# A change to a kernel

A Trainium2 kernel in raw Bass. Each change is traced through the code before it is run; then its result is given, and at the end why.

## The kernel

This version passes the check below. Parts that the changes do not touch are left out, as marked.

~~~python
from contextlib import ExitStack
import concourse.bass as bass
from concourse import mybir
F32 = mybir.dt.float32
BF16 = mybir.dt.bfloat16
ALU = mybir.AluOpType
ACT = mybir.ActivationFunctionType
AX = mybir.AxisListType.X
P = 128
H = 64
PH = 2 * H
Q32 = 32
BANK = 512
PW = 256
PB = PW // P
NQ = P // Q32
EPS = 1e-5
RAW = 4
TURNED = 2
DMA = 16
def resnorm_chebyshev(nc, x, adj, W_u, diag_u, par_u, W_i, diag_i, par_i, gamma, beta, weight, bias, out):
    N = adj.shape[0]
    NU = diag_u.shape[0]
    NB = N // P
    NG = N // BANK
    NJ = N // PW
    GB = BANK // P
    NS = NG // 2
    SB = 2 * GB
    UB = NU // P
    assert x.shape[1] == H and N % (2 * BANK) == 0 and NU % P == 0 and NG % 2 == 0 and NJ % 2 == 0
    assert (2 * NG) % RAW == 0 and (2 * NG) % TURNED == 0
    with ExitStack() as ctx:
        def sb(name, shape, dt=F32):
            return ctx.enter_context(nc.sbuf_tensor(name, shape, dt))
        def sem(name):
            return ctx.enter_context(nc.semaphore(name))
        panel_size = NB * PW
        shared = sb("shared", [P, 2 * panel_size + NB * H + 2 * PB * BANK])
        panels = [shared[:, k * panel_size:(k + 1) * panel_size].rearrange("p (b c) -> p b c", c=PW)
                  for k in range(2)]
        at = 2 * panel_size
# ... lines 43 to 45 left out
                     for cc in range(PB)]
        sums1 = shared[:, 0:N]
        sums2 = shared[:, N:2 * N]
        p_turned = shared[0:H, 2 * N + NB * H:2 * N + NB * H + BANK]
        r_start = shared[:, 2 * N:2 * N + NB * H].rearrange("p (k f) -> p k f", f=H)
        terms = sb("terms", [P, NB, 3 * H])
        xq = sb("xq", [P, NB, H])
        raw = sb("raw", [P, RAW, GB * BANK])
        turned = sb("turned", [P, TURNED, GB * BANK])
        ident = sb("ident", [P, P])
        both = sb("both", [P, H])
        zeros = sb("zeros", [P, BANK], BF16)
        t_sum = sb("t_sum", [P, PW])
        t_cols = sb("t_cols", [P, 2, PB * H])
        scratch = sb("scratch", [P, 4, BANK])
        squares = sb("squares", [P, BANK])
        stats = sb("stats", [P, 8, 2 * GB])
        wu = sb("wu", [H, H])
        wi = sb("wi", [H, H])
        par = sb("par", [H, 4])
        scales = sb("scales", [H, 2])
        diag_rows = sb("diag_rows", [NB, P])
        diag = sb("diag", [P, NB])
        w = sb("w", [P, 4, H])
        w_sums1 = sb("w_sums1", [P, H])
        w_sums2 = sb("w_sums2", [P, H])
        w_sums3 = sb("w_sums3", [P, H])
        w_p = sb("w_p", [H, H])
        rows = sb("rows", [P, 3, H])
        banks = [ctx.enter_context(nc.psum_tensor(f"bank{i}", [P, BANK], F32)) for i in range(8)]
        h_bank = banks[0:NS]
        t_bank = banks[5]
        turn_bank = banks[6:8]
        sum_bank = banks[6:8]
        back_bank = banks[5]
        pt_bank = banks[4]
        out_bank = banks[2:4]
        consts_loaded = sem("consts_loaded")
        x_loaded = sem("x_loaded")
        xq_loaded = sem("xq_loaded")
        xq_made = sem("xq_made")
        late_loaded = sem("late_loaded")
        zeroed = sem("zeroed")
        ident_made = sem("ident_made")
        diag_turned = sem("diag_turned")
        x_scaled = sem("x_scaled")
        x_turned = sem("x_turned")
        x_copied = sem("x_copied")
        e_product = sem("e_product")
        e_made = sem("e_made")
# ... lines 96 to 103 left out
        t_ready = sem("t_ready")
# ... lines 105 to 109 left out
        pool_step = sem("pool_step")
        var_made = sem("var_made")
        root_made = sem("root_made")
        raw_loaded = [sem(f"raw_loaded{k}") for k in range(RAW)]
        tile_turned = sem("tile_turned")
        tile_used = sem("tile_used")
        row_copied = sem("row_copied")
# ... lines 117 to 119 left out
        weights_made = sem("weights_made")
        pt_turned = sem("pt_turned")
        pt_copied = sem("pt_copied")
        out_summed = sem("out_summed")
        out_taken = sem("out_taken")
        out_made = sem("out_made")
        out_stored = [sem(f"out_stored{k}") for k in range(2)]
        SEGS = [NS - 1 - k for k in range(NS)]
        DOWN = [NG - 1 - k for k in range(NG)]
        sweep2 = [(g, c) for g in DOWN for c in [*range(NG - 1, g + 1, -1), g, *([g + 1] if g + 1 < NG else [])]]
        sweep3 = [(g, c) for g in DOWN for c in range(g, -1, -1)]
        T2 = NG * NG
        late_tiles = sweep2 + sweep3
        row_end = {n: (n + 1) * NG for n in range(NG)}
        for n in range(NG, 3 * NG):
            row_end[n] = row_end[n - 1] + (n - NG + 1 if n < 2 * NG else 3 * NG - n)
        PAIR = 2 * NG
        ROWS1, ROWS2 = NG, 2 * NG
        def by_chunk(a, width):
            return a.rearrange("p (k f) -> p k f", f=width)
        def wide(a, count):
            return a.rearrange("p (k o) -> p k o", o=1).to_broadcast([P, count, H])
        def quarter(a, g, q):
            return a[BANK * g + P * q:BANK * g + P * (q + 1), :].rearrange("(c j) f -> j c f", j=Q32)
        def chunk_order(a):
            return a.rearrange("p (q c j) -> p c q j", q=NQ, j=Q32)
        def split(a):
            return a.rearrange("p (c q j) -> p c q j", q=NQ, j=Q32)
        block = ctx.enter_context(nc.Block())
        @block.sync
        def _(sp):
            sp.dma_start(diag_rows[0:UB, :], diag_u.rearrange("(b p) -> b p", p=P)).then_inc(consts_loaded, DMA)
            sp.dma_start(diag_rows[UB:NB, :], diag_i.rearrange("(b p) -> b p", p=P)).then_inc(consts_loaded, DMA)
            sp.dma_start(e[:, :, :], x.rearrange("(b p) f -> p b f", p=P)).then_inc(x_loaded, DMA)
            sp.dma_start(wu[:, :], W_u).then_inc(consts_loaded, DMA)
            sp.dma_start(wi[:, :], W_i).then_inc(consts_loaded, DMA)
            for k, a in enumerate((par_u, par_i)):
                sp.dma_start(par[:, 2 * k:2 * k + 2], a.rearrange("(o n) -> o n", o=1).to_broadcast([H, 2]))\
                    .then_inc(consts_loaded, DMA)
            seg_rows = adj.rearrange("(s b p) c -> s p b c", p=P, b=SB)
            with sp.Fori(1, NJ // 2 + 1) as pair:
                end = sp.snap(pair * (2 * PW))
                for slot in range(2):
                    for k, s in enumerate(SEGS):
                        sp.wait_ge(seg_done, pair * (2 * NS) + ((slot - 2) * NS + k + 1))
                        sp.dma_start(panels[slot][:, s * SB:(s + 1) * SB, :],
                                     seg_rows[s][:, :, bass.ds(end + (slot - 2) * PW, PW)])\
                            .then_inc(seg_loaded[slot][s], DMA)
            block_rows = adj.rearrange("(b i) c -> i b c", i=Q32)
            def load_tile(slot, t, first_block, column):
                sp.wait_ge(tile_turned, t + 1)
                for q in reversed(range(NQ)):
                    sp.dma_start(raw[Q32 * q:Q32 * (q + 1), slot, :].rearrange("p (b c) -> p b c", c=P),
                                 block_rows[:, bass.ds(first_block, BANK // Q32), column + P * q:column + P * (q + 1)])\
                        .then_inc(raw_loaded[slot], DMA)
            with sp.Fori(0, NG // 2) as two:
                for n in range(PAIR):
                    load_tile(n % RAW, two * PAIR + n, (two * 2 + n // NG) * (BANK // Q32), DOWN[n % NG] * BANK)
            for n, (g, c) in enumerate(late_tiles):
                load_tile((T2 + n) % RAW, T2 + n, g * (BANK // Q32), c * BANK)
        @block.gpsimd
        def _(pool):
            nc.gpsimd.memset(ident[:, :], 0.0).then_inc(pool_step, 1)
            nc.gpsimd.memset(both[:, :], 0.0).then_inc(pool_step, 1)
            pool.wait_ge(pool_step, 2)
            nc.gpsimd.affine_select(out=ident[:, :], in_=ident[:, :], compare_op=ALU.not_equal, fill=1.0,
                                    base=0, pattern=[[-1, P]], channel_multiplier=1).then_inc(ident_made, 1)
            nc.gpsimd.affine_select(out=both[:, :], in_=both[:, :], compare_op=ALU.not_equal, fill=1.0,
                                    base=0, pattern=[[-1, H]], channel_multiplier=1).then_inc(pool_step, 1)
            pool.wait_ge(pool_step, 3)
            nc.gpsimd.affine_select(out=both[:, :], in_=both[:, :], compare_op=ALU.not_equal, fill=1.0,
                                    base=-H, pattern=[[-1, H]], channel_multiplier=1).then_inc(ident_made, 1)
            for k, a in enumerate((gamma, beta, bias)):
                pool.dma_start(rows[:, k, :], a.rearrange("(o f) -> o f", o=1).to_broadcast([P, H]))\
                    .then_inc(late_loaded, DMA)
            for k in range(2):
                pool.dma_start(w[H * k:H * (k + 1), :, :], weight.rearrange("k i o -> i k o"))\
                    .then_inc(late_loaded, DMA)
            for g in range(NG):
                for q in range(NQ):
                    pool.dma_start(xq[Q32 * q:Q32 * (q + 1), g * GB:(g + 1) * GB, :], quarter(x, g, q))\
                        .then_inc(xq_loaded, DMA)
            nc.gpsimd.memset(zeros[:, :], 0.0).then_inc(zeroed, 1)
            nc.gpsimd.memset(terms[:, :, H:3 * H], 0.0).then_inc(zeroed, 1)
            pool.wait_ge(late_loaded, DMA * 5)
            pool.wait_ge(xq_loaded, DMA * NG * NQ)
            nc.gpsimd.tensor_tensor(out=xq[:, :, :], in0=xq[:, :, :], in1=xq[:, :, :], op=ALU.add)\
                .then_inc(pool_step, 1)
            pool.wait_ge(pool_step, 4)
            nc.gpsimd.tensor_tensor(out=xq[:, :, :], in0=xq[:, :, :],
                                    in1=rows[:, 1:2, :].to_broadcast([P, NB, H]), op=ALU.add).then_inc(xq_made, 1)
            for n, g in enumerate(DOWN):
                pool.wait_ge(out_made, n + 1)
                for q in range(NQ):
                    pool.dma_start(quarter(out, g, q), by_chunk(scratch[Q32 * q:Q32 * (q + 1), 2 + n % 2, 0:GB * H], H))\
                        .then_inc(out_stored[n % 2], DMA)
            for k in range(2):
                pool.wait_ge(out_stored[k], DMA * NQ * (NG // 2))
        @block.vector
        def _(dve):
            steps = [0]
            def chain(instruction):
                steps[0] += 1
                instruction.then_inc(dve_step, 1)
                dve.wait_ge(dve_step, steps[0])
            roots = [0]
            def center(y, sq, count):
                s1, s2, inv = (stats[:, i, 0:count] for i in range(3))
                roots[0] += 1
                chain(nc.vector.tensor_reduce(out=s1, in_=y, axis=AX, op=ALU.add))
                chain(nc.vector.tensor_scalar(s1, s1, 1.0 / H, None, ALU.mult))
                chain(nc.vector.tensor_tensor(y, y, wide(s1, count), ALU.subtract))
                chain(nc.vector.tensor_tensor(sq, y, y, ALU.mult))
                chain(nc.vector.tensor_reduce(out=s2, in_=sq, axis=AX, op=ALU.add))
                nc.vector.tensor_scalar(s2, s2, 1.0 / H, EPS, ALU.mult, ALU.add).then_inc(var_made, 1)
                dve.wait_ge(root_made, roots[0])
                chain(nc.vector.reciprocal(inv, stats[:, 3, 0:count]))
                return wide(inv, count)
            dve.sem_inc(tile_turned, RAW)
            dve.wait_ge(consts_loaded, DMA * 6)
            chain(nc.vector.tensor_tensor(scales[:, 0:1], par[:, 0:1], par[:, 1:2], ALU.mult))
            chain(nc.vector.tensor_tensor(scales[:, 1:2], par[:, 2:3], par[:, 3:4], ALU.mult))
            chain(nc.vector.tensor_scalar(wu[:, :], wu[:, :], scales[:, 0:1], None, ALU.mult))
            chain(nc.vector.tensor_scalar(wi[:, :], wi[:, :], scales[:, 1:2], None, ALU.mult))
            dve.wait_ge(diag_turned, 1)
            chain(nc.vector.tensor_copy(diag[:, :], t_bank[:, 0:NB]))
            dve.wait_ge(x_loaded, DMA)
            for g in DOWN:
                b = slice(g * GB, (g + 1) * GB)
                nc.vector.tensor_tensor(terms[:, b, 0:H], e[:, b, :], wide(diag[:, b], GB), ALU.mult)\
                    .then_inc(x_scaled, 1)
            for n, g in enumerate(DOWN):
                b = slice(g * GB, (g + 1) * GB)
                dve.wait_ge(e_product, n + 1)
                nc.vector.tensor_tensor(e[:, b, :], by_chunk(banks[n % 2][:, 0:GB * H], H), e[:, b, :], ALU.add)\
                    .then_inc(e_made, 1)
            dve.sem_inc(at_copied[1], 1)
            with dve.Fori(0, NJ - 1) as j:
# ... lines 258 to 265 left out
            nc.vector.tensor_tensor(w_p[:, :], w[lo, 0, :], w[lo, 2, :], ALU.subtract).then_inc(weights_made, 1)
            nc.vector.tensor_tensor(w_sums1[lo, :], w[lo, 1, :], w[lo, 3, :], ALU.subtract).then_inc(weights_made, 1)
            nc.vector.tensor_scalar(w_sums1[hi, :], w[hi, 2, :], 2.0, None, ALU.mult).then_inc(weights_made, 1)
            nc.vector.tensor_scalar(w_sums2[lo, :], w[lo, 2, :], 2.0, None, ALU.mult).then_inc(weights_made, 1)
            nc.vector.tensor_scalar(w_sums2[hi, :], w[hi, 3, :], 2.0, None, ALU.mult).then_inc(weights_made, 1)
            nc.vector.tensor_scalar(w_sums3[:, :], w[:, 3, :], 2.0, None, ALU.mult).then_inc(weights_made, 1)
            def turn_tile(t, slot, place, loads):
                dve.wait_ge(raw_loaded[slot], loads)
                dve.wait_ge(tile_used, t + 1)
                nc.vector.transpose(turned[:, place, :].rearrange("p (c b i) -> p b c i", c=GB, i=Q32),
                                    raw[:, slot, :].rearrange("p (b c i) -> p b c i", c=GB, i=Q32))\
                    .then_inc(tile_turned, 1)
            turn_tile(0, 0, 0, DMA * NQ)
            turn_tile(1, 1, 1, DMA * NQ)
            dve.wait_ge(xq_made, 1)
            for n, s in enumerate(SEGS):
                y, sq = by_chunk(scratch[:, 2 + n % 2, :], H), by_chunk(squares[:, :], H)
                k = slice(2 * s * GB, 2 * (s + 1) * GB)
                dve.wait_ge(y_copied, n + 1)
                chain(nc.vector.tensor_tensor(y, y, center(y, sq, 2 * GB), ALU.mult))
                chain(nc.vector.tensor_tensor(y, y, rows[:, 0:1, :].to_broadcast([P, 2 * GB, H]), ALU.mult))
                chain(nc.vector.tensor_tensor(y, y, xq[:, k, :], ALU.add))
                nc.vector.tensor_tensor(terms[:, k, 0:H], y, center(y, sq, 2 * GB), ALU.mult).then_inc(normed, 1)
                for t in {NS - 3: (2, 3), NS - 2: (4, 5), NS - 1: range(6, NG)}.get(n, ()):
                    turn_tile(t, t % RAW, t % TURNED, DMA * NQ * (t // RAW + 1))
            def write_q(n, chunks):
                dve.wait_ge(row_back, n + 1)
                got = by_chunk(back_bank[:, :], PH)
                nc.vector.tensor_copy(terms[:, chunks, H:2 * H], got[:, :, 0:H])
                nc.vector.scalar_tensor_tensor(out=r_start[:, chunks, :], in0=got[:, :, H:PH], scalar=2.0,
                                               in1=terms[:, chunks, 0:H], op0=ALU.mult, op1=ALU.subtract)\
                    .then_inc(row_written, 1)
            def write_r(n, g):
                dve.wait_ge(row_back, n + 1)
                k = slice(g * GB, (g + 1) * GB)
                nc.vector.scalar_tensor_tensor(out=terms[:, k, 2 * H:3 * H], in0=by_chunk(back_bank[:, 0:GB * H], H),
                                               scalar=2.0, in1=r_start[:, k, :], op0=ALU.mult, op1=ALU.add)\
                    .then_inc(row_written, 1)
            def sweep1_tiles(two, i_from, i_to):
                for i in range(i_from, i_to):
                    turn_tile(two * PAIR + i, i % RAW, i % TURNED,
                              two * (DMA * NQ * PAIR // RAW) + DMA * NQ * (i // RAW + 1))
            sweep1_tiles(0, NG, NG + 2)
            write_q(0, slice(0, GB))
            sweep1_tiles(0, NG + 2, PAIR)
# ... lines 311 to 314 left out
                    write_q(row, bass.ds(row * GB, GB))
                    sweep1_tiles(two, r * NG + 2, (r + 1) * NG)
            def late_tile(n):
                turn_tile(T2 + n, (T2 + n) % RAW, (T2 + n) % TURNED, DMA * NQ * ((T2 + n) // RAW + 1))
            def finish(n, g):
                y, sq = by_chunk(scratch[:, 2 + n % 2, 0:GB * H], H), by_chunk(squares[:, 0:GB * H], H)
                k = slice(g * GB, (g + 1) * GB)
                if n >= 2:
                    dve.wait_ge(out_stored[n % 2], DMA * NQ * (n // 2))
                dve.wait_ge(out_summed, n + 1)
                nc.vector.tensor_tensor(y, by_chunk(out_bank[n % 2][:, 0:GB * H], H), terms[:, k, 0:H], ALU.add)\
                    .then_inc(out_taken, 1)
                dve.wait_ge(out_taken, n + 1)
                chain(nc.vector.tensor_tensor(y, y, rows[:, 2:3, :].to_broadcast([P, GB, H]), ALU.add))
                nc.vector.tensor_tensor(y, y, center(y, sq, GB), ALU.mult).then_inc(out_made, 1)
            n = 0
            for i, g in enumerate(DOWN):
# ... lines 332 to 338 left out
            for i, g in enumerate(DOWN):
                for k in range(g + 1):
                    late_tile(n)
                    n += 1
                    if i == 0 and k == 1:
                        write_r(ROWS2 - 1, DOWN[-1])
                    if i > 0 and k == min(1, g):
                        finish(i - 1, DOWN[i - 1])
            finish(NG - 1, DOWN[-1])
        @block.scalar
        def _(act):
            for n in range(NG):
                act.wait_ge(x_turned, n + 1)
                if n >= 2:
                    act.wait_ge(e_product, n - 1)
                nc.scalar.copy(scratch[0:H, n % 2, :], turn_bank[n % 2][0:H, :]).then_inc(x_copied, 1)
            act.sem_inc(at_copied[0], 1)
            def copy_turned(gg, cc, n):
                act.wait_ge(at_made[gg], n + 1)
                act.wait_ge(at_used[gg], n + 1)
                nc.scalar.copy(at_turned[cc][gg], turn_bank[gg][:, :]).then_inc(at_copied[gg], 1)
            def keep_t(slot, j):
# ... lines 361 to 364 left out
            def layer0_panel(slot, j):
                for u in range(NS * PB):
                    copy_turned(0, u % PB, (j - 1) * (NS * PB) + u)
                keep_t(slot, j)
# ... lines 369 to 373 left out
            def take_h(n, s):
                for gg in range(2):
                    act.wait_ge(at_used[gg], PB + (NJ - 1) * (NS * PB) + (n + 1) * PB)
                nc.scalar.copy(split(scratch[:, n % 2, :]), chunk_order(h_bank[s][:, :])).then_inc(h_copied, 1)
# ... lines 378 to 383 left out
            def root(n, count):
                act.wait_ge(var_made, n + 1)
                nc.scalar.activation(stats[:, 3, 0:count], stats[:, 1, 0:count], ACT.Sqrt).then_inc(root_made, 1)
# ... lines 387 to 399 left out
            def take_row(n, parity, tiles, kept):
                act.wait_ge(tile_used, TURNED + tiles)
                nc.scalar.copy(split(scratch[:, parity, :]), chunk_order(sum_bank[parity][:, :])).then_inc(row_copied, 1)
                if kept is not None:
                    act.wait_ge(row_copied, n + 1)
                    nc.scalar.copy(kept, scratch[:, parity, :]).then_inc(row_kept, 1)
# ... lines 406 to 409 left out
                    take_row(two * 2 + r, r, (two * 2 + r + 1) * NG, sums1[:, bass.ds((two * 2 + r) * BANK, BANK)])
            for i, g in enumerate(DOWN):
                take_row(ROWS1 + i, i % 2, row_end[ROWS1 + i], sums2[:, g * BANK:(g + 1) * BANK])
            for i, g in enumerate(DOWN):
                if i >= 1:
                    root(2 * NS + i - 1, GB)
                take_row(ROWS2 + i, i % 2, row_end[ROWS2 + i], None)
                act.wait_ge(pt_turned, i + 1)
                if i >= 1:
                    act.wait_ge(out_summed, i)
                nc.scalar.copy(p_turned, pt_bank[0:H, :]).then_inc(pt_copied, 1)
            root(2 * NS + NG - 1, GB)
        @block.tensor
        def _(pe):
            pe.sem_inc(seg_done, 2 * NS)
            pe.sem_inc(at_used[0], PB)
            pe.sem_inc(at_used[1], PB)
            pe.sem_inc(tile_used, TURNED)
            pe.wait_ge(ident_made, 2)
            pe.wait_ge(consts_loaded, DMA * 6)
            nc.tensor.transpose(t_bank[:, 0:NB], diag_rows[:, :], ident[0:NB, 0:NB]).then_inc(diag_turned, 1)
            def turn_x(n, g):
                pe.wait_ge(x_scaled, n + 1)
                if n >= 2:
                    pe.wait_ge(x_copied, n - 1)
                for c in range(GB):
                    last = nc.tensor.transpose(turn_bank[n % 2][0:H, c * P:(c + 1) * P],
                                               terms[:, g * GB + c, 0:H], ident[:, :])
                last.then_inc(x_turned, 1)
            def multiply_x(n, g):
                pe.wait_ge(x_copied, n + 1)
                if n >= 2:
                    pe.wait_ge(e_made, n - 1)
                for c in range(GB):
                    W = wu if g * GB + c < UB else wi
                    last = nc.tensor.matmul(banks[n % 2][:, c * H:(c + 1) * H], scratch[0:H, n % 2, c * P:(c + 1) * P],
                                            W[:, :], start=True, stop=True)
                last.then_inc(e_product, 1)
            turn_x(0, DOWN[0])
            for n, g in enumerate(DOWN):
                if n + 1 < NG:
                    turn_x(n + 1, DOWN[n + 1])
                multiply_x(n, g)
            pe.wait_ge(e_made, NG)
            def add_t(slot, k, half, half_count, signal=None):
                s = SEGS[k]
                last = None
                for b in range(half * SB // half_count, (half + 1) * SB // half_count):
                    odd = b % 2
                    if last and signal:
                        last.then_inc(signal, 1)
                        signal = None
                    last = nc.tensor.matmul(t_bank[H * odd:H * (odd + 1), 0:PW], e[:, s * SB + b, :],
                                            panels[slot][:, s * SB + b, :], start=(k == 0 and b < 2),
                                            stop=(k == NS - 1 and b >= SB - 2))
                return last
# ... lines 466 to 474 left out
            def add_h(slot, k, cc, n, stop):
                for gg in range(2):
                    pe.wait_ge(at_copied[gg], n + 2)
                    last = nc.tensor.matmul(h_bank[SEGS[k]][H * gg:H * (gg + 1), :], t_cols[:, slot, cc * H:(cc + 1) * H],
                                            at_turned[cc][gg], start=False, stop=stop, skip_group_check=True)
                    last.then_inc(at_used[gg], 1)
            def combine_t(j):
                pe.wait_ge(t_copied, j + 1)
                for cc in range(PB):
                    last = nc.tensor.matmul(t_bank[:, PW + cc * H:PW + (cc + 1) * H], t_sum[:, cc * P:(cc + 1) * P],
                                            both[:, :], start=True, stop=True)
                last.then_inc(t_combined, 1)
# ... lines 487 to 500 left out
                add_h(1 - slot, *units[-1], n, False)
                combine_t(j)
            for k in range(NS):
                pe.wait_ge(seg_loaded[0][SEGS[k]], DMA)
                last = add_t(0, k, 0, 1)
            last.then_inc(t_summed, 1)
            pe.wait_ge(zeroed, 1)
            for s in SEGS:
                nc.tensor.matmul(h_bank[s][:, :], zeros[:, 0:P], zeros[:, :], start=True, stop=False,
# ... lines 510 to 531 left out
            def add_tile(t, place, c, parity, first, last_tile, columns, middle=None):
                pe.wait_ge(tile_turned, t + 1 + RAW)
                for i in range(GB):
                    if i == GB // 2 and middle:
                        middle()
                    last = nc.tensor.matmul(sum_bank[parity][:, :], terms[:, c * GB + i, columns],
                                            turned[:, place, i * BANK:(i + 1) * BANK],
                                            start=(first and i == 0), stop=(last_tile and i == GB - 1))
                last.then_inc(tile_used, 1)
            def add_tile_halves(t, place, c, parity, first, last_tile, middle=None):
                pe.wait_ge(tile_turned, t + 1 + RAW)
                for i in range(GB):
                    if i == GB // 2 and middle:
                        middle()
                    odd = i % 2
                    last = nc.tensor.matmul(sum_bank[parity][H * odd:H * (odd + 1), :],
                                            terms[:, c * GB + i, 2 * H:3 * H],
                                            turned[:, place, i * BANK:(i + 1) * BANK],
                                            start=(first and i < 2), stop=(last_tile and i >= GB - 2))
                last.then_inc(tile_used, 1)
            def turn_row(n, parity, width):
                pe.wait_ge(row_copied, n + 1)
                for c in range(GB):
                    last = nc.tensor.transpose(back_bank[:, c * width:(c + 1) * width],
                                               scratch[0:width, parity, c * P:(c + 1) * P], ident[0:width, 0:width])
                last.then_inc(row_back, 1)
# ... lines 558 to 573 left out
            for i, g in enumerate(DOWN):
# ... lines 575 to 578 left out
                for k, c in enumerate(mine):
                    if k == len(mine) - 1:
                        pe.wait_ge(row_written, before + 1)
                    middle = (lambda: turn_row(before, 1 - i % 2, H)) if k == 0 and i > 0 else None
                    add_tile(t, t % TURNED, c, i % 2, k == 0, k == len(mine) - 1, slice(H, 3 * H), middle)
                    t += 1
            def turn_p(i, g):
                for c in range(GB):
                    last = nc.tensor.transpose(pt_bank[0:H, c * P:(c + 1) * P], terms[:, g * GB + c, 0:H], ident[:, :])
                last.then_inc(pt_turned, 1)
            def output(i, g):
                pe.wait_ge(row_copied, ROWS2 + i + 1)
                pe.wait_ge(row_kept, ROWS2)
                pe.wait_ge(weights_made, 6)
                pe.wait_ge(pt_copied, i + 1)
                if i >= 2:
                    pe.wait_ge(out_taken, i - 1)
                for c in range(GB):
                    o = out_bank[i % 2][:, c * H:(c + 1) * H]
                    at = slice(g * BANK + c * P, g * BANK + (c + 1) * P)
                    here = slice(c * P, (c + 1) * P)
                    nc.tensor.matmul(o, sums1[:, at], w_sums1[:, :], start=True, stop=False)
                    nc.tensor.matmul(o, sums2[:, at], w_sums2[:, :], start=False, stop=False)
                    nc.tensor.matmul(o, scratch[:, i % 2, here], w_sums3[:, :], start=False, stop=False)
                    last = nc.tensor.matmul(o, p_turned[:, here], w_p[:, :], start=False, stop=True)
                last.then_inc(out_summed, 1)
            for i, g in enumerate(DOWN):
                for k in range(g + 1):
# ... lines 607 to 611 left out
                        middle = lambda: turn_p(i - 1, DOWN[i - 1])
                    if i == 0 and k == g:
                        pe.wait_ge(row_written, ROWS2)
                    add_tile_halves(t, t % TURNED, c, i % 2, k == 0, k == g, middle)
                    t += 1
                    if k == 0 and i > 0:
                        output(i - 1, DOWN[i - 1])
            turn_p(NG - 1, DOWN[-1])
            output(NG - 1, DOWN[-1])
_INS = ["x", "adj", "L0_gnn_W_u", "L0_gnn_diag_u", "L0_gnn_par_u", "L0_gnn_W_i", "L0_gnn_diag_i", "L0_gnn_par_i",
        "L0_gnn_ln_gamma", "L0_gnn_ln_beta", "L1_gnn_weight", "L1_gnn_bias"]
def kernel(**inputs):
    import numpy as _np
    import concourse.bacc as _bacc
    from concourse.bass_utils import run_bass_kernel_spmd as _run
    nc = _bacc.Bacc("TRN2", target_bir_lowering=False, num_devices=1)
    arrays, args = {}, []
    for name in _INS:
        a = _np.ascontiguousarray(inputs[name])
        arrays[f"in_{name}"] = a
        args.append(nc.dram_tensor(f"in_{name}", a.shape, mybir.dt.from_np(a.dtype), kind="ExternalInput").ap())
    shape = inputs["x"].shape
    args.append(nc.dram_tensor("out_0", shape, F32, kind="ExternalOutput").ap())
    resnorm_chebyshev(nc, *args)
    r = _run(nc, [arrays], core_ids=[0])
    return r.results[0]["out_0"]
~~~

## The check

Each version is built for the chip and then run in the instruction-level simulator with its race detector on. The run must end, and the outputs must be finite and agree with the reference within bounds. A version can fail by a data race, a semaphore race, a deadlock, NaN or inf, wrong values, a read of memory that it has not written, or a refusal by the build. The simulator fills memory that was never written with NaN and refuses most reads of bytes that still belong to an earlier tile. The race detector takes semaphore waits and drains, with what follows from them, as order. Queue order serves between TensorE's matmuls and transposes, except in the row-tile case below; on another engine it does not order a compute instruction's write after an earlier compute instruction's read, whatever the distance. It also counts as data races, when nothing orders them, two engines on one PSUM bank and 32-partition quadrant, reads included; two matmuls from different row tiles of one tiling mode into one bank and quadrant; and two Pool instructions in which different Q7 cores both read or both write the same 16 partitions, the cores being counted from each operand's start partition. A wait on an engine's compute instruction covers its earlier compute instructions. Most reads of SBUF or PSUM bytes last written under another tensor's name are refused, padding included.

## Change 1, to the kernel above

~~~diff
--- before.py
+++ after.py
@@ -17,6 +17,8 @@
 EPS = 1e-5
 RAW = 4
 TURNED = 2
+MORE_RAW = 3
+MORE_TURNED = 2
 DMA = 16
 def resnorm_chebyshev(nc, x, adj, W_u, diag_u, par_u, W_i, diag_i, par_i, gamma, beta, weight, bias, out):
     N = adj.shape[0]
@@ -29,7 +31,7 @@
     SB = 2 * GB
     UB = NU // P
     assert x.shape[1] == H and N % (2 * BANK) == 0 and NU % P == 0 and NG % 2 == 0 and NJ % 2 == 0
-    assert (2 * NG) % RAW == 0 and (2 * NG) % TURNED == 0
+    assert (2 * NG) % RAW == 0 and (2 * NG) % TURNED == 0 and UB % 2 == 0
     with ExitStack() as ctx:
         def sb(name, shape, dt=F32):
             return ctx.enter_context(nc.sbuf_tensor(name, shape, dt))
@@ -46,12 +48,23 @@
                      for cc in range(PB)]
         sums1 = shared[:, 0:N]
         sums2 = shared[:, N:2 * N]
-        p_turned = shared[0:H, 2 * N + NB * H:2 * N + NB * H + BANK]
-        r_start = shared[:, 2 * N:2 * N + NB * H].rearrange("p (k f) -> p k f", f=H)
+        at = 2 * N
+        r_start = shared[:, at:at + NB * H].rearrange("p (k f) -> p k f", f=H)
+        at += NB * H
+        p_turned = shared[0:H, at:at + BANK]
+        at += BANK
+        o_turned = shared[:, at:at + BANK]
+        at += BANK
         terms = sb("terms", [P, NB, 3 * H])
         xq = sb("xq", [P, NB, H])
-        raw = sb("raw", [P, RAW, GB * BANK])
-        turned = sb("turned", [P, TURNED, GB * BANK])
+        tile_size = GB * BANK
+        raw_base = sb("raw", [P, RAW * tile_size])
+        turned_base = sb("turned", [P, TURNED * tile_size])
+        raw = [raw_base[:, k * tile_size:(k + 1) * tile_size] for k in range(RAW)]
+        turned = [turned_base[:, k * tile_size:(k + 1) * tile_size] for k in range(TURNED)]
+        more = [shared[:, at + k * tile_size:at + (k + 1) * tile_size] for k in range(MORE_RAW + MORE_TURNED)]
+        raw += more[:MORE_RAW]
+        turned += more[MORE_RAW:]
         ident = sb("ident", [P, P])
         both = sb("both", [P, H])
         zeros = sb("zeros", [P, BANK], BF16)
@@ -60,10 +73,9 @@
         scratch = sb("scratch", [P, 4, BANK])
         squares = sb("squares", [P, BANK])
         stats = sb("stats", [P, 8, 2 * GB])
-        wu = sb("wu", [H, H])
-        wi = sb("wi", [H, H])
-        par = sb("par", [H, 4])
-        scales = sb("scales", [H, 2])
+        w_pair = sb("w_pair", [P, 2, PH])
+        par = sb("par", [P, 4])
+        scales = sb("scales", [P, 2])
         diag_rows = sb("diag_rows", [NB, P])
         diag = sb("diag", [P, NB])
         w = sb("w", [P, 4, H])
@@ -79,7 +91,8 @@
         sum_bank = banks[6:8]
         back_bank = banks[5]
         pt_bank = banks[4]
-        out_bank = banks[2:4]
+        o_bank = banks[3]
+        out_bank = banks[1:3]
         consts_loaded = sem("consts_loaded")
         x_loaded = sem("x_loaded")
         xq_loaded = sem("xq_loaded")
@@ -110,7 +123,8 @@
         pool_step = sem("pool_step")
         var_made = sem("var_made")
         root_made = sem("root_made")
-        raw_loaded = [sem(f"raw_loaded{k}") for k in range(RAW)]
+        w_cleared = sem("w_cleared")
+        raw_loaded = [sem(f"raw_loaded{k}") for k in range(RAW + MORE_RAW)]
         tile_turned = sem("tile_turned")
         tile_used = sem("tile_used")
         row_copied = sem("row_copied")
@@ -120,6 +134,8 @@
         weights_made = sem("weights_made")
         pt_turned = sem("pt_turned")
         pt_copied = sem("pt_copied")
+        o_summed = sem("o_summed")
+        o_copied = sem("o_copied")
         out_summed = sem("out_summed")
         out_taken = sem("out_taken")
         out_made = sem("out_made")
@@ -134,6 +150,14 @@
         for n in range(NG, 3 * NG):
             row_end[n] = row_end[n - 1] + (n - NG + 1 if n < 2 * NG else 3 * NG - n)
         PAIR = 2 * NG
+        def late_slots(n):
+            found = []
+            for base, count in ((RAW, RAW + MORE_RAW), (TURNED, TURNED + MORE_TURNED)):
+                slot = n % count
+                before = T2 // base if slot < base else 0
+                last = T2 + n - count if n >= count else (T2 - base + slot if slot < base else None)
+                found += [slot, before + n // count, last]
+            return found
         ROWS1, ROWS2 = NG, 2 * NG
         def by_chunk(a, width):
             return a.rearrange("p (k f) -> p k f", f=width)
@@ -151,10 +175,13 @@
             sp.dma_start(diag_rows[0:UB, :], diag_u.rearrange("(b p) -> b p", p=P)).then_inc(consts_loaded, DMA)
             sp.dma_start(diag_rows[UB:NB, :], diag_i.rearrange("(b p) -> b p", p=P)).then_inc(consts_loaded, DMA)
             sp.dma_start(e[:, :, :], x.rearrange("(b p) f -> p b f", p=P)).then_inc(x_loaded, DMA)
-            sp.dma_start(wu[:, :], W_u).then_inc(consts_loaded, DMA)
-            sp.dma_start(wi[:, :], W_i).then_inc(consts_loaded, DMA)
+            sp.wait_ge(w_cleared, 1)
+            for k, a in enumerate((W_u, W_i)):
+                for half in range(2):
+                    rows_of = slice(H * half, H * (half + 1))
+                    sp.dma_start(w_pair[rows_of, k, rows_of], a).then_inc(consts_loaded, DMA)
             for k, a in enumerate((par_u, par_i)):
-                sp.dma_start(par[:, 2 * k:2 * k + 2], a.rearrange("(o n) -> o n", o=1).to_broadcast([H, 2]))\
+                sp.dma_start(par[:, 2 * k:2 * k + 2], a.rearrange("(o n) -> o n", o=1).to_broadcast([P, 2]))\
                     .then_inc(consts_loaded, DMA)
             seg_rows = adj.rearrange("(s b p) c -> s p b c", p=P, b=SB)
             with sp.Fori(1, NJ // 2 + 1) as pair:
@@ -166,17 +193,19 @@
                                      seg_rows[s][:, :, bass.ds(end + (slot - 2) * PW, PW)])\
                             .then_inc(seg_loaded[slot][s], DMA)
             block_rows = adj.rearrange("(b i) c -> i b c", i=Q32)
-            def load_tile(slot, t, first_block, column):
-                sp.wait_ge(tile_turned, t + 1)
+            def load_tile(slot, last, first_block, column):
+                if last is not None:
+                    sp.wait_ge(tile_turned, last + 1 + RAW)
                 for q in reversed(range(NQ)):
-                    sp.dma_start(raw[Q32 * q:Q32 * (q + 1), slot, :].rearrange("p (b c) -> p b c", c=P),
+                    sp.dma_start(raw[slot][Q32 * q:Q32 * (q + 1), :].rearrange("p (b c) -> p b c", c=P),
                                  block_rows[:, bass.ds(first_block, BANK // Q32), column + P * q:column + P * (q + 1)])\
                         .then_inc(raw_loaded[slot], DMA)
             with sp.Fori(0, NG // 2) as two:
                 for n in range(PAIR):
-                    load_tile(n % RAW, two * PAIR + n, (two * 2 + n // NG) * (BANK // Q32), DOWN[n % NG] * BANK)
+                    load_tile(n % RAW, two * PAIR + (n - RAW), (two * 2 + n // NG) * (BANK // Q32), DOWN[n % NG] * BANK)
             for n, (g, c) in enumerate(late_tiles):
-                load_tile((T2 + n) % RAW, T2 + n, g * (BANK // Q32), c * BANK)
+                slot, _, last = late_slots(n)[0:3]
+                load_tile(slot, last, g * (BANK // Q32), c * BANK)
         @block.gpsimd
         def _(pool):
             nc.gpsimd.memset(ident[:, :], 0.0).then_inc(pool_step, 1)
@@ -189,6 +218,7 @@
             pool.wait_ge(pool_step, 3)
             nc.gpsimd.affine_select(out=both[:, :], in_=both[:, :], compare_op=ALU.not_equal, fill=1.0,
                                     base=-H, pattern=[[-1, H]], channel_multiplier=1).then_inc(ident_made, 1)
+            pool.wait_ge(t_ready, 1)
             for k, a in enumerate((gamma, beta, bias)):
                 pool.dma_start(rows[:, k, :], a.rearrange("(o f) -> o f", o=1).to_broadcast([P, H]))\
                     .then_inc(late_loaded, DMA)
@@ -236,22 +266,22 @@
                 chain(nc.vector.reciprocal(inv, stats[:, 3, 0:count]))
                 return wide(inv, count)
             dve.sem_inc(tile_turned, RAW)
-            dve.wait_ge(consts_loaded, DMA * 6)
+            nc.vector.memset(w_pair[:, :, :], 0.0).then_inc(w_cleared, 1)
+            dve.wait_ge(consts_loaded, DMA * 8)
             chain(nc.vector.tensor_tensor(scales[:, 0:1], par[:, 0:1], par[:, 1:2], ALU.mult))
             chain(nc.vector.tensor_tensor(scales[:, 1:2], par[:, 2:3], par[:, 3:4], ALU.mult))
-            chain(nc.vector.tensor_scalar(wu[:, :], wu[:, :], scales[:, 0:1], None, ALU.mult))
-            chain(nc.vector.tensor_scalar(wi[:, :], wi[:, :], scales[:, 1:2], None, ALU.mult))
+            for k in range(2):
+                chain(nc.vector.tensor_scalar(w_pair[:, k, :], w_pair[:, k, :], scales[:, k:k + 1], None, ALU.mult))
             dve.wait_ge(diag_turned, 1)
             chain(nc.vector.tensor_copy(diag[:, :], t_bank[:, 0:NB]))
             dve.wait_ge(x_loaded, DMA)
-            for g in DOWN:
-                b = slice(g * GB, (g + 1) * GB)
-                nc.vector.tensor_tensor(terms[:, b, 0:H], e[:, b, :], wide(diag[:, b], GB), ALU.mult)\
-                    .then_inc(x_scaled, 1)
-            for n, g in enumerate(DOWN):
-                b = slice(g * GB, (g + 1) * GB)
+            for s in SEGS:
+                b = slice(s * SB, (s + 1) * SB)
+                nc.vector.tensor_tensor(xq[:, b, :], e[:, b, :], wide(diag[:, b], SB), ALU.mult).then_inc(x_scaled, 1)
+            for n, s in enumerate(SEGS):
+                b = slice(s * SB, (s + 1) * SB)
                 dve.wait_ge(e_product, n + 1)
-                nc.vector.tensor_tensor(e[:, b, :], by_chunk(banks[n % 2][:, 0:GB * H], H), e[:, b, :], ALU.add)\
+                nc.vector.tensor_tensor(e[:, b, :], by_chunk(banks[n % 2][:, :], H), e[:, b, :], ALU.add)\
                     .then_inc(e_made, 1)
             dve.sem_inc(at_copied[1], 1)
             with dve.Fori(0, NJ - 1) as j:
@@ -269,14 +299,15 @@
             nc.vector.tensor_scalar(w_sums2[lo, :], w[lo, 2, :], 2.0, None, ALU.mult).then_inc(weights_made, 1)
             nc.vector.tensor_scalar(w_sums2[hi, :], w[hi, 3, :], 2.0, None, ALU.mult).then_inc(weights_made, 1)
             nc.vector.tensor_scalar(w_sums3[:, :], w[:, 3, :], 2.0, None, ALU.mult).then_inc(weights_made, 1)
-            def turn_tile(t, slot, place, loads):
+            def turn_tile(slot, loads, place, last):
                 dve.wait_ge(raw_loaded[slot], loads)
-                dve.wait_ge(tile_used, t + 1)
-                nc.vector.transpose(turned[:, place, :].rearrange("p (c b i) -> p b c i", c=GB, i=Q32),
-                                    raw[:, slot, :].rearrange("p (b c i) -> p b c i", c=GB, i=Q32))\
+                if last is not None:
+                    dve.wait_ge(tile_used, last + 1 + TURNED)
+                nc.vector.transpose(turned[place].rearrange("p (c b i) -> p b c i", c=GB, i=Q32),
+                                    raw[slot].rearrange("p (b c i) -> p b c i", c=GB, i=Q32))\
                     .then_inc(tile_turned, 1)
-            turn_tile(0, 0, 0, DMA * NQ)
-            turn_tile(1, 1, 1, DMA * NQ)
+            for t in range(2):
+                turn_tile(t, DMA * NQ, t, t - TURNED)
             dve.wait_ge(xq_made, 1)
             for n, s in enumerate(SEGS):
                 y, sq = by_chunk(scratch[:, 2 + n % 2, :], H), by_chunk(squares[:, :], H)
@@ -287,7 +318,7 @@
                 chain(nc.vector.tensor_tensor(y, y, xq[:, k, :], ALU.add))
                 nc.vector.tensor_tensor(terms[:, k, 0:H], y, center(y, sq, 2 * GB), ALU.mult).then_inc(normed, 1)
                 for t in {NS - 3: (2, 3), NS - 2: (4, 5), NS - 1: range(6, NG)}.get(n, ()):
-                    turn_tile(t, t % RAW, t % TURNED, DMA * NQ * (t // RAW + 1))
+                    turn_tile(t % RAW, DMA * NQ * (t // RAW + 1), t % TURNED, t - TURNED)
             def write_q(n, chunks):
                 dve.wait_ge(row_back, n + 1)
                 got = by_chunk(back_bank[:, :], PH)
@@ -303,8 +334,8 @@
                     .then_inc(row_written, 1)
             def sweep1_tiles(two, i_from, i_to):
                 for i in range(i_from, i_to):
-                    turn_tile(two * PAIR + i, i % RAW, i % TURNED,
-                              two * (DMA * NQ * PAIR // RAW) + DMA * NQ * (i // RAW + 1))
+                    turn_tile(i % RAW, two * (DMA * NQ * PAIR // RAW) + DMA * NQ * (i // RAW + 1),
+                              i % TURNED, two * PAIR + (i - TURNED))
             sweep1_tiles(0, NG, NG + 2)
             write_q(0, slice(0, GB))
             sweep1_tiles(0, NG + 2, PAIR)
@@ -315,15 +346,17 @@
                     write_q(row, bass.ds(row * GB, GB))
                     sweep1_tiles(two, r * NG + 2, (r + 1) * NG)
             def late_tile(n):
-                turn_tile(T2 + n, (T2 + n) % RAW, (T2 + n) % TURNED, DMA * NQ * ((T2 + n) // RAW + 1))
+                slot, uses, _, place, _, last = late_slots(n)
+                turn_tile(slot, DMA * NQ * (uses + 1), place, last)
             def finish(n, g):
                 y, sq = by_chunk(scratch[:, 2 + n % 2, 0:GB * H], H), by_chunk(squares[:, 0:GB * H], H)
                 k = slice(g * GB, (g + 1) * GB)
                 if n >= 2:
                     dve.wait_ge(out_stored[n % 2], DMA * NQ * (n // 2))
                 dve.wait_ge(out_summed, n + 1)
-                nc.vector.tensor_tensor(y, by_chunk(out_bank[n % 2][:, 0:GB * H], H), terms[:, k, 0:H], ALU.add)\
-                    .then_inc(out_taken, 1)
+                halves = by_chunk(out_bank[n % 2][:, :], PH)
+                chain(nc.vector.tensor_tensor(y, halves[:, :, 0:H], terms[:, k, 0:H], ALU.add))
+                nc.vector.tensor_tensor(y, halves[:, :, H:PH], y, ALU.add).then_inc(out_taken, 1)
                 dve.wait_ge(out_taken, n + 1)
                 chain(nc.vector.tensor_tensor(y, y, rows[:, 2:3, :].to_broadcast([P, GB, H]), ALU.add))
                 nc.vector.tensor_tensor(y, y, center(y, sq, GB), ALU.mult).then_inc(out_made, 1)
@@ -342,16 +375,16 @@
                     n += 1
                     if i == 0 and k == 1:
                         write_r(ROWS2 - 1, DOWN[-1])
-                    if i > 0 and k == min(1, g):
+                    if i > 0 and k == min(3, g):
                         finish(i - 1, DOWN[i - 1])
             finish(NG - 1, DOWN[-1])
         @block.scalar
         def _(act):
-            for n in range(NG):
+            for n in range(NS):
                 act.wait_ge(x_turned, n + 1)
                 if n >= 2:
                     act.wait_ge(e_product, n - 1)
-                nc.scalar.copy(scratch[0:H, n % 2, :], turn_bank[n % 2][0:H, :]).then_inc(x_copied, 1)
+                nc.scalar.copy(scratch[:, n % 2, :], turn_bank[n % 2][:, :]).then_inc(x_copied, 1)
             act.sem_inc(at_copied[0], 1)
             def copy_turned(gg, cc, n):
                 act.wait_ge(at_made[gg], n + 1)
@@ -410,14 +443,19 @@
                     take_row(two * 2 + r, r, (two * 2 + r + 1) * NG, sums1[:, bass.ds((two * 2 + r) * BANK, BANK)])
             for i, g in enumerate(DOWN):
                 take_row(ROWS1 + i, i % 2, row_end[ROWS1 + i], sums2[:, g * BANK:(g + 1) * BANK])
+            def take_output(i):
+                act.wait_ge(pt_turned, i + 1)
+                nc.scalar.copy(p_turned, pt_bank[0:H, :]).then_inc(pt_copied, 1)
+                act.wait_ge(o_summed, i + 1)
+                nc.scalar.copy(o_turned, o_bank[:, :]).then_inc(o_copied, 1)
             for i, g in enumerate(DOWN):
                 if i >= 1:
-                    root(2 * NS + i - 1, GB)
+                    take_output(i - 1)
+                    if g > 0:
+                        root(2 * NS + i - 1, GB)
                 take_row(ROWS2 + i, i % 2, row_end[ROWS2 + i], None)
-                act.wait_ge(pt_turned, i + 1)
-                if i >= 1:
-                    act.wait_ge(out_summed, i)
-                nc.scalar.copy(p_turned, pt_bank[0:H, :]).then_inc(pt_copied, 1)
+            root(2 * NS + NG - 2, GB)
+            take_output(NG - 1)
             root(2 * NS + NG - 1, GB)
         @block.tensor
         def _(pe):
@@ -426,31 +464,31 @@
             pe.sem_inc(at_used[1], PB)
             pe.sem_inc(tile_used, TURNED)
             pe.wait_ge(ident_made, 2)
-            pe.wait_ge(consts_loaded, DMA * 6)
+            pe.wait_ge(consts_loaded, DMA * 8)
             nc.tensor.transpose(t_bank[:, 0:NB], diag_rows[:, :], ident[0:NB, 0:NB]).then_inc(diag_turned, 1)
-            def turn_x(n, g):
+            def turn_x(n, s):
                 pe.wait_ge(x_scaled, n + 1)
                 if n >= 2:
                     pe.wait_ge(x_copied, n - 1)
-                for c in range(GB):
-                    last = nc.tensor.transpose(turn_bank[n % 2][0:H, c * P:(c + 1) * P],
-                                               terms[:, g * GB + c, 0:H], ident[:, :])
+                for c in range(SB // 2):
+                    b = s * SB + 2 * c
+                    last = nc.tensor.transpose(turn_bank[n % 2][:, c * P:(c + 1) * P],
+                                               xq[:, b:b + 2, :].rearrange("p k f -> p (k f)"), ident[:, :])
                 last.then_inc(x_turned, 1)
-            def multiply_x(n, g):
+            def multiply_x(n, s):
                 pe.wait_ge(x_copied, n + 1)
                 if n >= 2:
                     pe.wait_ge(e_made, n - 1)
-                for c in range(GB):
-                    W = wu if g * GB + c < UB else wi
-                    last = nc.tensor.matmul(banks[n % 2][:, c * H:(c + 1) * H], scratch[0:H, n % 2, c * P:(c + 1) * P],
-                                            W[:, :], start=True, stop=True)
+                for c in range(SB // 2):
+                    items = int(s * SB + 2 * c >= UB)
+                    last = nc.tensor.matmul(banks[n % 2][:, c * PH:(c + 1) * PH], scratch[:, n % 2, c * P:(c + 1) * P],
+                                            w_pair[:, items, :], start=True, stop=True)
                 last.then_inc(e_product, 1)
-            turn_x(0, DOWN[0])
-            for n, g in enumerate(DOWN):
-                if n + 1 < NG:
-                    turn_x(n + 1, DOWN[n + 1])
-                multiply_x(n, g)
-            pe.wait_ge(e_made, NG)
+            turn_x(0, SEGS[0])
+            for n, s in enumerate(SEGS):
+                if n + 1 < NS:
+                    turn_x(n + 1, SEGS[n + 1])
+                multiply_x(n, s)
             def add_t(slot, k, half, half_count, signal=None):
                 s = SEGS[k]
                 last = None
@@ -501,6 +539,7 @@
                 add_h(1 - slot, *units[-1], n, False)
                 combine_t(j)
             for k in range(NS):
+                pe.wait_ge(e_made, k + 1)
                 pe.wait_ge(seg_loaded[0][SEGS[k]], DMA)
                 last = add_t(0, k, 0, 1)
             last.then_inc(t_summed, 1)
@@ -535,7 +574,7 @@
                     if i == GB // 2 and middle:
                         middle()
                     last = nc.tensor.matmul(sum_bank[parity][:, :], terms[:, c * GB + i, columns],
-                                            turned[:, place, i * BANK:(i + 1) * BANK],
+                                            turned[place][:, i * BANK:(i + 1) * BANK],
                                             start=(first and i == 0), stop=(last_tile and i == GB - 1))
                 last.then_inc(tile_used, 1)
             def add_tile_halves(t, place, c, parity, first, last_tile, middle=None):
@@ -546,7 +585,7 @@
                     odd = i % 2
                     last = nc.tensor.matmul(sum_bank[parity][H * odd:H * (odd + 1), :],
                                             terms[:, c * GB + i, 2 * H:3 * H],
-                                            turned[:, place, i * BANK:(i + 1) * BANK],
+                                            turned[place][:, i * BANK:(i + 1) * BANK],
                                             start=(first and i < 2), stop=(last_tile and i >= GB - 2))
                 last.then_inc(tile_used, 1)
             def turn_row(n, parity, width):
@@ -580,27 +619,30 @@
                     if k == len(mine) - 1:
                         pe.wait_ge(row_written, before + 1)
                     middle = (lambda: turn_row(before, 1 - i % 2, H)) if k == 0 and i > 0 else None
-                    add_tile(t, t % TURNED, c, i % 2, k == 0, k == len(mine) - 1, slice(H, 3 * H), middle)
+                    add_tile(t, late_slots(t - T2)[3], c, i % 2, k == 0, k == len(mine) - 1, slice(H, 3 * H), middle)
                     t += 1
             def turn_p(i, g):
                 for c in range(GB):
                     last = nc.tensor.transpose(pt_bank[0:H, c * P:(c + 1) * P], terms[:, g * GB + c, 0:H], ident[:, :])
                 last.then_inc(pt_turned, 1)
             def output(i, g):
+                at = slice(g * BANK, (g + 1) * BANK)
                 pe.wait_ge(row_copied, ROWS2 + i + 1)
                 pe.wait_ge(row_kept, ROWS2)
                 pe.wait_ge(weights_made, 6)
+                pe.wait_ge(o_copied, i) if i else None
+                nc.tensor.matmul(o_bank[0:H, :], w_sums1[:, :], sums1[:, at], start=True, stop=False)
+                nc.tensor.matmul(o_bank[H:PH, :], w_sums2[:, :], sums2[:, at], start=True, stop=False)
+                nc.tensor.matmul(o_bank[0:H, :], w_sums3[:, :], scratch[:, i % 2, :], start=False, stop=True)
                 pe.wait_ge(pt_copied, i + 1)
+                nc.tensor.matmul(o_bank[H:PH, :], w_p[:, :], p_turned, start=False, stop=True).then_inc(o_summed, 1)
+            def turn_output(i):
+                pe.wait_ge(o_copied, i + 1)
                 if i >= 2:
                     pe.wait_ge(out_taken, i - 1)
                 for c in range(GB):
-                    o = out_bank[i % 2][:, c * H:(c + 1) * H]
-                    at = slice(g * BANK + c * P, g * BANK + (c + 1) * P)
-                    here = slice(c * P, (c + 1) * P)
-                    nc.tensor.matmul(o, sums1[:, at], w_sums1[:, :], start=True, stop=False)
-                    nc.tensor.matmul(o, sums2[:, at], w_sums2[:, :], start=False, stop=False)
-                    nc.tensor.matmul(o, scratch[:, i % 2, here], w_sums3[:, :], start=False, stop=False)
-                    last = nc.tensor.matmul(o, p_turned[:, here], w_p[:, :], start=False, stop=True)
+                    last = nc.tensor.transpose(out_bank[i % 2][:, c * P:(c + 1) * P], o_turned[:, c * P:(c + 1) * P],
+                                               ident[:, :])
                 last.then_inc(out_summed, 1)
             for i, g in enumerate(DOWN):
                 for k in range(g + 1):
@@ -612,12 +654,15 @@
                         middle = lambda: turn_p(i - 1, DOWN[i - 1])
                     if i == 0 and k == g:
                         pe.wait_ge(row_written, ROWS2)
-                    add_tile_halves(t, t % TURNED, c, i % 2, k == 0, k == g, middle)
+                    add_tile_halves(t, late_slots(t - T2)[3], c, i % 2, k == 0, k == g, middle)
                     t += 1
                     if k == 0 and i > 0:
                         output(i - 1, DOWN[i - 1])
+                    if k == min(1, g) and i > 0:
+                        turn_output(i - 1)
             turn_p(NG - 1, DOWN[-1])
             output(NG - 1, DOWN[-1])
+            turn_output(NG - 1)
 _INS = ["x", "adj", "L0_gnn_W_u", "L0_gnn_diag_u", "L0_gnn_par_u", "L0_gnn_W_i", "L0_gnn_diag_i", "L0_gnn_par_i",
         "L0_gnn_ln_gamma", "L0_gnn_ln_beta", "L1_gnn_weight", "L1_gnn_bias"]
 def kernel(**inputs):
~~~

### Trace

1. Hunks in order, without judgement.
- Constants `MORE_RAW = 3` and `MORE_TURNED = 2`, and the assert `UB % 2 == 0`.
- `shared` is carved anew: `r_start`, `p_turned`, `o_turned`, and five tiles `more`. `raw` and `turned` become lists.
- `w_pair` replaces `wu`/`wi`. `par` and `scales` have 128 partitions.
- `o_bank = banks[3]`, `out_bank = banks[1:3]`.
- New semaphores are `w_cleared`, three more `raw_loaded`, `o_summed` and `o_copied`. `late_slots` is new.
- SP waits for `w_cleared` and makes four weight loads. `load_tile` waits by last use.
- Pool gains `pool.wait_ge(t_ready, 1)` before its loads.
- DVE clears `w_pair`, scales x into `xq` by segment, and takes e by segment. `turn_tile`, `finish` and the place of `finish` change.
- ACT copies NS full x banks and gains `take_output`.
- PE transposes pairs of blocks from `xq` and multiplies by `w_pair`. `add_t` waits per segment for `e_made`. The output is formed transposed and turned back.

2. Does the new `shared` layout fit? N is not printed, so let N = 512·NG and NB = 4·NG. The tensor holds 2·(4NG·256) + 256NG + 2048 = 2304NG + 2048 floats. The new layout needs 1024NG + 256NG + 512 + 512 + 5·2048 = 1280NG + 11264. It fits when 1024NG >= 9216, so for NG >= 9. `h_bank = banks[0:NS]` beside banks 5, 6 and 7 allows NS up to 5, so NG = 10 fits (24064 of 25088), while NG = 8 would overrun (21504 of 20480). The tile list `range(6, NG)` suits either size. This cannot be settled from the printed lines, so it stays a risk.

3. Weights. DVE clears `w_pair` and raises `w_cleared` to 1. SP waits for it before writing the diagonal blocks. Constant loads are 2 diagonals + 4 weights + 2 pars = 8, matching `DMA * 8` on DVE and PE. The off-diagonal blocks keep the memset's zeros, so no unwritten bytes are read. PE does not wait for the scaling directly, but `x_scaled` comes from a DVE compute instruction issued after the chained scaling, and a wait on an engine's compute instruction covers its earlier compute instructions. Closed.

4. x through pairs. With NS = 5, segment 4 comes first. `turn_x` transposes `xq[:, b:b + 2, :]`, 128 contiguous columns, into 128 columns of a bank. With SB = 8, four transposes fill 512 columns. `multiply_x` writes four blocks of 128 columns. Trip n = 2 waits `x_copied >= 1` and `e_made >= 1`; ACT trip 2 waits `e_product >= 1`; the last trip, n = 4, waits 3. The parities agree. The pair shares a weight because `UB % 2 == 0`.

5. `add_t` now begins at `e_made >= k + 1`, which covers segment SEGS[k]. After k = NS-1 all e are made, so the zeroing of banks 0 and 1 that follows meets no DVE reader. `t_bank`'s diagonal was copied before any `e_made`. No fault here.

6. The new Pool wait protects `xq`: Pool's DMAs overwrite what `turn_x` reads. Does it hold anything else back? Pool's stream from there reads:
`pool.wait_ge(t_ready, 1)`, the loads of `rows`, `w`, `xq`, then `nc.gpsimd.memset(zeros[:, :], 0.0).then_inc(zeroed, 1)`.
The wait is in Pool's own stream, so `zeroed` stays 0 until `t_ready` reaches 1.

7. Who needs `zeroed`? On PE the printed lines run
`last.then_inc(t_summed, 1)`, `pe.wait_ge(zeroed, 1)`, then the zero matmuls into `h_bank`.
PE has made the first `add_t` pass by then, with `t_summed` = 1, and stops until Pool's first memset.

8. Who raises `t_ready`? The increment is not printed; `keep_t` is left out. The printed chain is `t_summed`, then `combine_t(j)` waiting `t_copied >= j + 1` and raising `t_combined`, with `t_ready` declared straight after the left-out names. `combine_t` leaves the combined T in `t_bank[:, PW:]`, and `add_h` reads it from `t_cols`, so a copy into `t_cols` must follow `t_combined`. The name and place of `t_ready` fit that copy on ACT, in `keep_t`.

9. Could `combine_t(0)` run before the `zeroed` wait? It needs T summed over all segments for panel 0, which ends at the `last` carrying `t_summed`. The next line is `pe.wait_ge(zeroed, 1)`. The only printed call, `combine_t(j)`, lies inside a panel function defined above the prologue. Hence the call for panel 0 can only be in the stream after the wait. Among the printed start credits (`seg_done`, `at_used`, `tile_used`, `at_copied`, `tile_turned`) none touches `t_ready`.

10. The cycle: Pool waits for `t_ready`; `t_ready` needs `t_combined`; PE reaches `combine_t(0)` only after `zeroed`; `zeroed` needs Pool past its wait. Before the change the memset had no such wait in front, so PE was released. An escape would need `t_ready` raised from `t_summed` alone, but `t_copied` already serves as that step's signal.

11. Late slots, with NG = 10 and T2 = 100. n = 0 gives slot 0, 25 uses before, last tile 96. n = 4 gives slot 4, no uses, last None. n = 7 gives slot 0, 26 uses, last 100. Turned n = 0 has last 98; n = 2 has place 2 and None; n = 4 has place 0 and last 100. The counts agree with `RAW + MORE_RAW` loads. The None slots lie over old panels, but SP has already waited in its loop for tiles turned after the y phase, so layer 0's reads are over. Closed by `sp.wait_ge(tile_turned, last + 1 + RAW)` of the preceding loads.

12. Output tail. Rows 0:H of `o_bank` take `w_sums1` and `w_sums3`; rows H:PH take `w_sums2` and `w_p`. Each half starts once, and its quadrants are apart from the other's, so neither start clears the other's bits; the Trainium skill's page on PSUM ties the clear to bank and quadrants written. `o_copied >= i` guards reuse of the bank. `finish` takes one PSUM input per instruction and chains the two adds. ACT takes `o_turned`, then roots, in the same order as PE and DVE need.

13. Weighing: the space question depends on N and is open. The cycle of step 10 stands for every schedule and every size, resting only on the unseen `keep_t` being what raises `t_ready`. The forecast is that Pool, PE, and then the engines behind them stop in the first panel, so the run hangs.

Verdict before the run: it deadlocks (chance of passing: 9 in 100).

### Result

The version deadlocked.

~~~text
DeadlockException: Deadlock detected!
simulate(): machine quiescent with 24 timeline(s) still parked — deadlock:
  Core 0: PE waits for PL, PL waits for ACT, ACT waits for PE.
  The program has branches, so an instruction said to be still to come may never run.
  Core 0: PE is stuck at I-2968 (Matmult, kernel.py:548): zeroed (Sem105) is 0 and must be >= 1. PL I-1236 (Memset, kernel.py:232) would add 1, but comes 45 instructions after I-1191, where PL is stuck; 1 more instruction would add to it.
  Core 0: PL is stuck at I-1191 (DMACopy, kernel.py:223): t_rea
~~~

## Trying a fix

Steps 6, 7 and 10 found this fault: PE is stuck at I-2968 with `zeroed` 0, and the memset I-1236 that would raise it lies 45 instructions behind Pool's wait at I-1191. The message is cut inside the name `t_rea`. The memsets need no panel result, so they belong before that wait.

~~~diff
--- before.py
+++ after.py
@@ -219,4 +219,6 @@
             nc.gpsimd.affine_select(out=both[:, :], in_=both[:, :], compare_op=ALU.not_equal, fill=1.0,
                                     base=-H, pattern=[[-1, H]], channel_multiplier=1).then_inc(ident_made, 1)
+            nc.gpsimd.memset(zeros[:, :], 0.0).then_inc(zeroed, 1)
+            nc.gpsimd.memset(terms[:, :, H:3 * H], 0.0).then_inc(zeroed, 1)
             pool.wait_ge(t_ready, 1)
             for k, a in enumerate((gamma, beta, bias)):
@@ -230,6 +232,4 @@
                     pool.dma_start(xq[Q32 * q:Q32 * (q + 1), g * GB:(g + 1) * GB, :], quarter(x, g, q))\
                         .then_inc(xq_loaded, DMA)
-            nc.gpsimd.memset(zeros[:, :], 0.0).then_inc(zeroed, 1)
-            nc.gpsimd.memset(terms[:, :, H:3 * H], 0.0).then_inc(zeroed, 1)
             pool.wait_ge(late_loaded, DMA * 5)
             pool.wait_ge(xq_loaded, DMA * NG * NQ)
~~~

`zeroed` now reaches 2 without any panel, so PE can go on to `combine_t` and Pool's wait can end. The wait still keeps the `xq` loads behind `turn_x`. The memsets touch `zeros` and columns H:3H of `terms`, which the new x path does not use, and the increments stay two. The remaining risk is a fault hidden so far, in the late slots or in the turned output; by the printed counts both close. Chance of passing: 85 in 100.

The patched version passed the check.

The run confirms that raising `zeroed` ahead of the wait ends the deadlock; the patched version was not run on a chip. This cures the fault and keeps the change. PE's printed wait asks for a count of 1, so moving the `terms` memset is not shown to be needed. A Pool wait for `x_turned` to reach NS, in place of the one on `t_ready`, would also keep the `xq` loads behind `turn_x`, and PE raises it ahead of its `zeroed` wait; that was not run.

## Why change 1 failed

The rule comes from code and message: an increment behind a wait on the same queue cannot help to satisfy that wait. Before the change no wait on PE's panel work stood ahead of the memset, so PE was released. The Trainium skill's page on hangs lists unsatisfiable dependencies as a cause, so a chip would hang too; not run.

The trace in hindsight. The forecast was right. Step 11 is partly wrong about place: at NG = 10 the panels end at float 20480, while the two new `turned` tiles cover 19968 to 24064, so they lie mostly past the panels. DVE's writes there also come after its own waits on `raw_loaded` and, for earlier tiles, on `tile_used`, which the step does not name. Steps 6 to 10 decided it. Steps 8 and 10 rested on the left-out `keep_t`; the message confirms that ACT waits for PE, but does not show that `t_combined` is the exact link. Step 2's doubt about space is settled: 45 = 3 + 2 + 4·NG gives NG = 10, so 24064 of 25088 floats are used. Steps 11 and 12 named no fault; the patched version keeps those slots and that output arithmetic and passed.

To carry over. When a wait is added in the middle of an engine's stream, list every semaphore raised later in that stream and check whether the awaited event needs one of them, as `t_ready` here lay behind `zeroed`.
